# A change to a kernel

A Trainium2 kernel in raw Bass. Each change is traced through the code before it is run; then its result is given, and at the end why.

## The inputs

From the reference program:

~~~python
kernel_name = 'mk_flamingo_gated_d4_seqx_r4_f0add8'
~~~

The reference program's inputs, by name, type and shape:

~~~text
x: float32 [8, 256, 256]
ctx_768: float32 [8, 77, 192]
mask_BxS_bf1: bool [8, 256]
mask_BxS2_bf1: bool [8, 77]
g_xattn: float32 [4]
g_ffn: float32 [4]
L0_xattn_Wq: float32 [256, 128]
L0_xattn_Wk: float32 [192, 128]
L0_xattn_Wv: float32 [192, 256]
L0_xattn_W_film_in: float32 [256, 512]
L0_xattn_b_film_in: float32 [512]
L0_xattn_W_film_out: float32 [256, 512]
L0_xattn_b_film_out: float32 [512]
L0_xattn_g_norm_in: float32 [256]
L0_xattn_b_norm_in: float32 [256]
L0_xattn_g_norm_out: float32 [256]
L0_xattn_b_norm_out: float32 [256]
L0_xattn_g_ffn: float32 [256]
L0_xattn_b_ffn: float32 [256]
L0_xattn_W1: float32 [256, 1024]
L0_xattn_b1: float32 [1024]
L0_xattn_W2: float32 [1024, 256]
L0_xattn_b2: float32 [256]
L0_xattn_log_dt: float32 [256]
L0_xattn_A_re: float32 [256, 64]
L0_xattn_A_im: float32 [256, 64]
L0_xattn_C_re: float32 [256, 64]
L0_xattn_C_im: float32 [256, 64]
L0_xattn_D_skip: float32 [256]
L0_xattn_mod_gate: float32 []
L0_ffn_w_router: float32 [256, 8]
L0_ffn_w1: float32 [8, 256, 1024]
L0_ffn_b1: float32 [8, 1024]
L0_ffn_w2: float32 [8, 1024, 256]
L0_ffn_b2: float32 [8, 256]
L1_xattn_w_q: float32 [256, 1024]
L1_xattn_w_k: float32 [192, 1024]
L1_xattn_w_v: float32 [192, 1024]
L1_xattn_w_out: float32 [1024, 256]
L1_xattn_b_out: float32 [256]
L1_ffn_W1: float32 [8, 256, 1024]
L1_ffn_b1: float32 [8, 1024]
L1_ffn_W2: float32 [8, 1024, 256]
L1_ffn_b2: float32 [8, 256]
L1_ffn_Wr: float32 [256, 8]
L1_ffn_br: float32 [8]
L2_xattn_Wq: float32 [256, 1024]
L2_xattn_Wk: float32 [192, 1024]
L2_xattn_Wv: float32 [192, 1024]
L2_xattn_Wout: float32 [1024, 256]
L2_xattn_bout: float32 [256]
L2_ffn_router_w: float32 [8, 256]
L2_ffn_gate_w: float32 [8, 704, 256]
L2_ffn_up_w: float32 [8, 704, 256]
L2_ffn_down_w: float32 [8, 256, 704]
L3_xattn_Wq: float32 [256, 512]
L3_xattn_Wk: float32 [192, 512]
L3_xattn_Wv: float32 [192, 512]
L3_xattn_Wo: float32 [512, 256]
L3_xattn_bo: float32 [256]
L3_ffn_Wg: float32 [16, 256]
L3_ffn_We_gate: float32 [16, 128, 256]
L3_ffn_We_up: float32 [16, 128, 256]
L3_ffn_We_down: float32 [16, 256, 128]
L3_ffn_Ws_gate: float32 [512, 256]
L3_ffn_Ws_up: float32 [512, 256]
L3_ffn_Ws_down: float32 [256, 512]
L3_ffn_Wsg: float32 [1, 256]
~~~

## The kernel

This version passes the check below. Parts that the changes do not touch are left out, as marked.

~~~python
import math
from contextlib import ExitStack
import concourse.bass as bass
from concourse import mybir
F32 = mybir.dt.float32
F16 = mybir.dt.float16
U32 = mybir.dt.uint32
U8 = mybir.dt.uint8
ALU = mybir.AluOpType
ACT = mybir.ActivationFunctionType
X = mybir.AxisListType.X
P = 128
B, S, D = 8, 256, 256
NT = B * S // P
KD = D // P
G, DV = 77, 192
KC, CP = 2, DV // 2
GA = B * G
EPS = 1e-5
WSCALE = 64.0
INV = 1.0 / WSCALE
NEG = -1.0e30
SLOT = 4096
PIECE = 2048
# ... lines 25 to 32 left out
KROW = 384
R_GIN, R_BIN, R_GF, R_BF, R_GOUT, R_BOUT = range(6)
R_FI, R_FO, NR_ = 6, 8, 10
# ... lines 36 to 41 left out
NRC = 48 + 34
J_X0, J_F0, J_X1, J_X2, J_X3, J_SH, J_E3 = 0, 1, 2, 4, 6, 7, 8
def build(nc, a, out):
    ctx = ExitStack()
    with ctx:
        def sb(name, shape, dt=F32):
            return ctx.enter_context(nc.sbuf_tensor(name, shape, dt))
        def sem(name):
            return ctx.enter_context(nc.semaphore(name))
        x = sb("x_resid", [P, NT, D])
        xT = sb("xT", [P, 2, KD, B * S], F16)
        raw = sb("w_raw", [P, 2, PIECE])
# ... lines 54 to 56 left out
        less = sb("less", [P, 8, 8])
        tok1 = sb("token_numbers", [P, NT])
        wsp = sb("w_split", [P, 2, 2, SLOT], F16)
        ctxs = sb("ctx_split", [CP, 2, KC, GA], F16)
# ... lines 61 to 66 stand in the diff
        cst = sb("consts", [P, NCST])
        ident, iota = cst[:, 0:P], cst[:, C_IOTA:C_IOTA + 16]
        sc = sb("scalars", [P, 17])
        tg = sb("tanh_gates", [P, 8])
        wgt = sb("expert_weights", [P, NT, 17])
        st6 = sb("bn_stats", [P, NT, 6])
        mean = sb("mean", [P, NT])
        rstd = sb("rstd", [P, NT])
        sm = sb("small", [P, 8, NT])
        xn = sb("xn", [P, 4, D])
# ... lines 77 to 79 left out
        tmk = sb("text_mask", [P, NT])
# ... lines 81 to 84 left out
        ps = ctx.enter_context(nc.psum_tensor("ps", [P, 8, 512], F32))
        kdram = nc.dram_tensor("s4_kernel", [D, KROW, 2], F16, kind="Internal").ap()
        xnd = nc.dram_tensor("normed_rows", [B * S, D], F32, kind="Internal").ap()
        xacc = nc.dram_tensor("residual_rows", [B * S + TROWS, D], F32, kind="Internal").ap()
        wd = [nc.dram_tensor(f"split_experts_{l}", [8, P, (N1[l] + N2[l]) // 2], F32, kind="Internal").ap() for l in range(3)]
        class Area:
            def __init__(self, at=0):
                self.at = at
            def f32(self, *dims):
                n = math.prod(dims)
                v = arena[:, self.at:self.at + n]
                self.at += n
                assert self.at <= ARENA, self.at
                return shaped(v, dims)
            def f16(self, *dims):
                n = math.prod(dims)
                v = arena[:, self.at:self.at + n // 2].bitcast(F16)
                self.at += n // 2
                assert self.at <= ARENA, self.at
                return shaped(v, dims)
        def shaped(v, dims):
            if len(dims) == 1:
                return v
            names = "abcde"[:len(dims)]
            return v.rearrange(f"p ({' '.join(names)}) -> p {' '.join(names)}",
                               **{n: d for n, d in zip(names, dims)})
# ... lines 111 to 126 left out
        def credit(name, n):
            s = sem(name)
            credits.append((s, n))
            return s
# ... lines 131 to 139 left out
        def mm3(out_ap, lhs, rhs, start, stop):
            pe.matmul(out_ap, lhs(0), rhs(0), start=start, stop=False)
            pe.matmul(out_ap, lhs(0), rhs(1), start=False, stop=False)
            return pe.matmul(out_ap, lhs(1), rhs(0), start=False, stop=stop)
# ... lines 144 to 148 left out
        def settled(eng):
            eng.reg_add(carrier[id(eng)], carrier[id(eng)], 1)
        def start_carrier(eng):
            eng.reg_mov(carrier[id(eng)], 0)
        class Norm:
# ... lines 154 to 156 left out
            xn, full, hi = sem("norm_tile_ready"), sem("norm_tile_transposed"), sem("norm_hi_ready")
# ... lines 158 to 183 left out
            def act_stats(self):
                act.wait_ge(self.var, self.rs + 1)
                act.activation(sm[:, 3], sm[:, 2], ACT.Sqrt, bias=eps_t[:, 0:1]).then_inc(self.std, 1)
# ... lines 187 to 189 left out
            def dve_low(self, i):
                for k in range(4):
                    t = 4 * i + k
                    dve.wait_ge(self.hi, self.rt + t + 1)
                    dve.tensor_tensor(xT[:, 1, :, bass.ds(t * P, P)], ps[:, k, 0:D].rearrange("p (c n) -> p c n", c=KD),
                                      xT[:, 0, :, bass.ds(t * P, P)], ALU.subtract).then_inc(self.free, 1)
            def dve_kept(self, i):
                for k in range(4):
                    self.normalise(self.keep[:, 4 * i + k, :], 4 * i + k).then_inc(self.xn, 1)
            def dve_tiles(self):
# ... lines 200 to 207 left out
                with dve.Fori(0, NT // 4) as i:
# ... lines 209 to 213 left out
                    for k in range(4):
                        dve.tensor_tensor(xn[:, k], xn[:, k], b, ALU.add).then_inc(self.xn, 1)
                    self.dve_low(i)
            def pe_tile(self, t, k, src):
                pe.wait_ge(self.xn, self.rt + t + 1)
# ... lines 219 to 235 left out
            def act_tiles(self):
                with act.Fori(0, NT // 4) as i:
                    for k in range(4):
# ... lines 239 to 241 left out
                        act.activation(xT[:, 0, :, bass.ds(t * P, P)], ps[:, k, 0:D].rearrange("p (c n) -> p c n", c=KD),
                                       ACT.Copy).then_inc(self.hi, 1)
# ... lines 244 to 261 left out
        class Route:
# ... lines 263 to 303 left out
            def tiles(self):
                layer, den = self.layer, self.den
# ... lines 306 to 397 left out
            def pe_part(self):
                if self.layer < 3:
                    pe.wait_ge(self.sel, self.layer + 1)
                    pe.matmul(ps[:, 5, 0:NT * 8], tri[:], self.h[:, :, 0:8], start=True, stop=True)
                    for t in range(NT - 1):
                        rest = NT - 1 - t
                        src = self.h[:, t:t + 1, 0:8].to_broadcast([P, rest, 8])
# ... lines 405 to 423 left out
            def act_part(self):
# ... lines 425 to 427 left out
                if self.layer < 3:
                    for t in range(NT):
                        if t % 4 == 0:
                            act.wait_ge(self.s_oh, 4 * self.layer + t // 4 + 1)
                        m = act.activation(self.oh_tok[:, 2 * t:2 * t + 2, :], self.oh_hi[:, 2 * t:2 * t + 2, :], ACT.Copy,
                                           scale=tok1[:, t:t + 1])
                        if t % 4 == 3:
                            m.then_inc(self.s_tk, 1)
            def dve_part(self):
# ... lines 437 to 448 left out
                m1 = self.mx[:, :, 0:1].to_broadcast([P, NT, ne])
                m2 = self.mx[:, :, 1:2].to_broadcast([P, NT, ne])
# ... lines 451 to 475 left out
                den = self.den[:]
# ... lines 477 to 508 left out
        NCH = B * S // TOK
# ... lines 510 to 740 left out
            def walk(self, fori, eng):
                NH = self.NH
                def body(i, k, last):
                    nxt = (i, 1) if k == 0 else (i + 1, 0)
                    for j in range(NH):
                        nx = j + self.LAG
                        if nx < NH:
                            eng.up(i, k, nx)
                        elif not last:
                            eng.up(*nxt, nx - NH)
                        eng.down(i, k, j)
                        if j == self.turn_at and not last:
                            eng.turn(*nxt)
                eng.turn(0, 0)
                for j in range(self.LAG):
                    eng.up(0, 0, j)
                eng.slot_weights()
                with fori(0, NTILE // 2) as i:
                    body(i, 0, False)
                    body(i, 1, False)
                body(NTILE // 2, 0, True)
# ... lines 762 to 1031 left out
            def walk(self, fori, eng):
                on_act = isinstance(eng, AttnACT)
                bodies, tail = (self.bodies_act, self.tail_act) if on_act else (self.bodies, self.tail)
                for e in self.first:
                    eng.event(*e, 0)
                for body in bodies[:self.h]:
                    for e in body:
                        eng.event(*e, 0)
                with fori(0, B - 1 - self.h) as i:
                    for e in bodies[self.h]:
                        eng.event(*e, i)
                for e in bodies[B - 1] + tail:
                    eng.event(*e, 0)
# ... lines 1045 to 1132 left out
        class AttnPE:
# ... lines 1134 to 1181 left out
            def pv(self, g, bk, k):
                A = self.A
                if A.merged:
                    at = 0 if k == "pvhalf" else S
                    for kc in range(5):
                        rows = A.kc[kc]
# ... lines 1188 to 1198 left out
        class AttnACT:
            def __init__(self, A):
                self.A = A
            def event(self, k, b, g, i):
# ... lines 1203 to 1210 left out
                elif k == "scores":
                    for t in range(2):
                        act.wait_ge(A.s_ar, 2 * T + t + 1)
                        if A.merged:
                            act.activation(A.pr[:, r, t, :].rearrange("p (a n) -> p a n", a=2),
                                           ps[:, 2 * t:2 * t + 2, 0:GA // 2], ACT.Exp,
                                           scale=-1.0, bias=A.mx[:, r, t, 0:1],
                                           accum_out=A.sm[:, r, t, 0:1])
                            act.drain().then_inc(A.s_ex, 1)
                        else:
                            for h in range(4):
                                m = act.activation(A.pr[:, r, t, h, :], ps[:, 2 * r + t, h * G:(h + 1) * G], ACT.Exp,
                                                   scale=-1.0, bias=A.mx[:, r, t, h:h + 1])
                            m.then_inc(A.s_ex, 1)
                elif k == "norm":
# ... lines 1226 to 1232 left out
                    else:
                        act.activation(A.heads(r, 0), A.pr[:, r, :, :, :], ACT.Copy).then_inc(A.s_hi, 2)
        class AttnDVE:
            def __init__(self, A):
                self.A = A
            def event(self, k, b, g, i):
                A = self.A
                T, r = b * A.G + g + i * A.G, g % 2
                if k in ("kv", "k", "v", "q", "pv"):
                    key = (k, b, g)
                    dve.wait_ge(A.s_ph, A.high[key] + A.sh * i + 1)
                    for view, dst, scale in A.entry(k, b, g, i)[1] if k != "pv" else [A.odrain(g)]:
# ... lines 1245 to 1250 left out
                elif k == "low":
                    if A.merged:
                        for t in range(2):
                            dve.wait_ge(A.s_hi, 2 * T + t + 1)
                            dve.scalar_tensor_tensor(A.hl[:, r, t, 1, 0:GA], A.pr[:, r, t, :], A.sm[:, r, t, 1:2],
                                                     A.hl[:, r, t, 0, 0:GA], ALU.mult, ALU.subtract).then_inc(A.s_lo, 1)
                    else:
                        dve.wait_ge(A.s_hi, 2 * T + 2)
                        dve.tensor_tensor(A.heads(r, 1), A.pr[:, r, :, :, :], A.heads(r, 0), ALU.subtract).then_inc(A.s_lo, 2)
# ... lines 1260 to 1264 left out
            def maxima(self, T, g, r):
                A = self.A
                for t in range(2):
                    dve.wait_ge(A.s_sf, 2 * T + t + 1)
                    if A.merged:
                        src = ps[:, 2 * t:2 * t + 2, 0:GA // 2]
                        dve.tensor_reduce(A.mx[:, r, t, 0:1], src, mybir.AxisListType.XY, ALU.min).then_inc(A.s_ar, 1)
                    else:
                        src = ps[:, 2 * r + t, 0:4 * G].rearrange("p (h k) -> p h k", h=4)
                        dve.tensor_reduce(A.mx[:, r, t, :], src, X, ALU.min).then_inc(A.s_ar, 1)
            def norm(self, T, r):
                A = self.A
                dve.wait_ge(A.s_ex, 2 * T + 2 + A.cex)
                if A.merged:
                    dve.reciprocal(A.sm[:, r, :, 1:2], A.sm[:, r, :, 0:1]).then_inc(A.s_p, 1)
# ... lines 1280 to 1287 left out
        class AttnSP:
            def __init__(self, A, sp):
                self.A, self.sp = A, sp
            def run(self, between):
                A, sp = self.A, self.sp
                for T in range(B * A.G):
# ... lines 1294 to 1300 left out
                    for t in range(2):
                        sp.wait_ge(A.s_lo, 2 * T + t + 1)
# ... lines 1303 to 1346 left out
        class KGen:
# ... lines 1348 to 1365 left out
            def act_part(self):
                n = [0]
                def step(dst, src, fn, **kw):
                    n[0] += 1
                    act.wait_ge(self.s_d, n[0])
                    act.activation(dst, src, fn, **kw)
                    act.drain().then_inc(self.s_a, 1)
# ... lines 1373 to 1500 left out
        L0 = Area()
        xtext = L0.f32(NT, D)
        u = L0.f16(2, NT, D)
        ystart = L0.at
# ... lines 1505 to 1511 stand in the diff
        class Attn0:
            def __init__(self):
                ar = Area(ystart)
                self.q = ar.f16(2, S)
                self.k = ar.f16(2, H0 * G)
                self.v = ar.f16(2, D)
                self.s = ar.f32(2, H0, G)
# ... lines 1519 to 1625 stand in the diff
                                  bcast(iota, 8), ALU.add)
                dve.tensor_tensor(less[:], bcast(iota[:, 0:8], 8), iota[:, 0:8].unsqueeze(2).to_broadcast([P, 8, 8]), ALU.is_lt)
                dve.tensor_scalar(tok1[:], cst[:, C_TOK:C_TOK + NT], 1.0, None, ALU.add)
                dve.wait_ge(s_rows, N_ROWS)
                dve.tensor_copy(self.mb[:].rearrange("p a b -> p (a b)"), mk8[:])
                dve.tensor_copy(tmk[:], tm8[:])
                dve.memset(self.k[:].rearrange("p a b -> p (a b)"), 0.0)
# ... lines 1633 to 1725 stand in the diff
                        g = TR * i + par
                        act.wait_ge(self.s_tfree, g + 1)
                        src = bass.AP(tensor=kdram.tensor, offset=g * (TG * KROW * 2),
                                      ap=[[2, P], [KROW * 2, TG], [1, 2 * S]])
                        act.dma_start(tz[:, par].rearrange("p d l c -> p d (l c)"), src).then_inc(self.s_t[par], 16)
            def pe_part(self):
                with pe.Fori(0, D // TG // TR) as i:
                    for par in range(TR):
                        g = TR * i + par
                        pe.wait_ge(self.s_t[par], 16 * (i + 1))
                        pe.wait_ge(self.s_yfree, g + 1)
                        for k in range(TG):
                            d = g * TG + k
                            o = ps[:, par, k * NT:(k + 1) * NT]
                            def uu(h, a0=0, st=1):
                                return u[:, h, a0::st, bass.ds(d, 1)].rearrange("p t o -> p (t o)")
                            mm3(o, lambda h: tz[:, par, k, 0:P, h], lambda h: uu(h), True, True)
                            for a_, b_ in ((0, 0), (0, 1), (1, 0)):
                                m = pe.matmul(o[:, 1::2], tz[:, par, k, P:2 * P, a_], uu(b_, 0, 2), start=False,
# ... lines 1745 to 1781 stand in the diff
        def finish_stage():
            n = stage[0]
            prog["dve"].append(lambda: barrier(dve, 2, n))
# ... lines 1785 to 1801 left out
        def load_rows():
            act.dma_start(rows[:], a["rows"].partition_broadcast(P)).then_inc(s_rows, 16)
# ... lines 1804 to 1917 left out
        def job_pieces(job, parts):
            r = []
            for n, (src, rows_, at) in enumerate(parts):
                w = src.shape[1]
                r.append(Piece(src, rows_, w, job=job, at=at, first=n == 0, last=n == len(parts) - 1).number)
            return r
# ... lines 1924 to 1927 left out
        def expert_pieces(name, layer, cuts):
# ... lines 1929 to 1934 left out
                if layer == 2:
                    r.append(Piece(a[name + "r"][e], 64, D, dram=wd[2][e][:, 4096:4096 + D]).number)
            pieces[r[-1]].last_of_group = True
# ... lines 1938 to 1944 stand in the diff
        STREAM += expert_pieces("we0", 0, full_cuts) + [e0]
        HOOKS[e0] = job_pieces(J_X1, halves("wx1")) + job_pieces(J_X1 + 1, halves("wx1c"))
        gates[len(pieces)] = n1.stage + 1
# ... lines 1948 to 1963 left out
        def sp_piece(sp):
            def load(n):
# ... lines 1966 to 1968 left out
                sp.dma_start(raw[0:p.rows, n % 2, 0:p.n], p.src).then_inc(s_raw[n % 2], 16)
# ... lines 1970 to 1977 left out
        def pool_piece(pool):
            def split(n):
# ... lines 1980 to 1989 left out
                at = p.at if p.dram is None else 0
                to = stg[:, p.staged % 2] if p.dram is not None else wsp[0:p.rows, p.job % 2]
                height = p.rows if p.dram is None else P
                if height > p.rows:
# ... lines 1994 to 1999 stand in the diff
                pool.drain()
                for c0, c1 in blocks:
                    pool.tensor_copy(to[:, 0, at + c0:at + c1], raw[0:height, n % 2, c0:c1])
# ... lines 2003 to 2008 left out
                    pool.drain().then_inc(s_w, 1)
            return split
        tmpw = wsp[:].rearrange("p a h n -> p (a h n)").bitcast(F32)
# ... lines 2012 to 2017 stand in the diff
        def _(sp):
            sp.dma_start(cst[:], a["cst"]).then_inc(s_const, 16)
            sp.dma_start(xT[:].rearrange("p a b c -> p (a b c)")[:, 0:8 * D].bitcast(F32), a["s4"]).then_inc(s_const, 16)
            sp.dma_start(LDT, a["ldt"].partition_broadcast(P)).then_inc(s_const, 16)
            sp.dma_start(sc[:], a["sc"].partition_broadcast(P)).then_inc(s_const, 16)
            sp.dma_start(mk8[:], a["cmask"].partition_broadcast(P)).then_inc(s_const, 16)
            sp.dma_start(tm8[:], a["tmask"]).then_inc(s_const, 16)
            sp.wait_ge(s_zero, 1)
# ... lines 2026 to 2031 stand in the diff
                sp.dma_start(b2r[r:r + 1, 17 * D:20 * D], a["brow"].rearrange("(a n) -> a n", a=1)).then_inc(s_tmp, 16)
            sp.dma_start(x[:], a["x"]).then_inc(s_x, 16)
            def biases():
# ... lines 2035 to 2069 left out
        def _(pool):
# ... lines 2071 to 2073 left out
                pool.memset(spare[:, col:col + 1], 0.0).then_inc(s, n)
            pool.memset(ones[:], 1.0)
            pool.memset(eps_t[:], EPS)
            pool.memset(b2s.rearrange("p a b -> p (a b)"), 0.0)
# ... lines 2078 to 2084 stand in the diff
                i.then_inc(s_pst, 1)
                pool.wait_ge(s_pst, n_step[0])
            ch = [ctxs[:, h].rearrange("p k n -> p (k n)") for h in range(2)]
            step(pool.tensor_copy(ch[0], ctxr))
# ... lines 2089 to 2093 left out
            for r in (0, 32):
                step(pool.tensor_scalar(b2r[r:r + 1], b2r[r:r + 1], WSCALE, 1.0, ALU.mult, ALU.mult))
                step(pool.tensor_copy(b2f[r:r + 1], b2r[r:r + 1]))
            step(pool.tensor_tensor(b2f[32:33], b2r[32:33], b2f[32:33], ALU.subtract))
# ... lines 2098 to 2103 stand in the diff
                    for n in BESIDE[step_]:
                        split(n)
                elif isinstance(step_, Sorted):
                    SortedPool(step_, pool).run(lambda t: t - 3 in HOOKS[step_] and split(HOOKS[step_][t - 3]))
# ... lines 2108 to 2110 left out
        def _(_pe):
# ... lines 2112 to 2115 left out
        def _(_act):
# ... lines 2117 to 2120 left out
        def _(_dve):
# ... lines 2122 to 2129 left out
    def kp(w, rows=P):
# ... lines 2131 to 2187 left out
~~~

## The check

Each version is built for the chip and then run in the instruction-level simulator with its race detector on. The run must end, and the outputs must be finite and agree with the reference within bounds. A version can fail by a data race, a semaphore race, a deadlock, NaN or inf, wrong values, a read of memory that it has not written, or a refusal by the build. The simulator fills memory that was never written with NaN and refuses most reads of bytes that still belong to an earlier tile.

## Change 1, to the kernel above

~~~diff
--- before.py
+++ after.py
@@ -61,6 +61,7 @@
         rws = sb("router_split", [P, 2, NRC], F16)
         b1c = sb("b1_cols", [P, 136])
         b2m = sb("b2_mlp_out", [33, 4, D], F16)
+        frow = sb("film_rows", [33, 4 * D], F16)
         ones = sb("ones16", [P, P], F16)
         tri = sb("tri16", [P, P], F16)
         rev = sb("rev16", [P, P], F16)
@@ -1505,7 +1506,9 @@
         y = L0.f32(NT, D)
         rows = L0.f32(NROW)
         TG, TR = 4, 4
+        tz0 = L0.at
         tz = L0.f16(TR, TG, S, 2)
+        f0s = L0.f32(NT, D)
         H0, DH0, KTOP = 4, 32, 32
         def row(n, w=D):
             return rows[:, n * D:n * D + w]
@@ -1519,107 +1522,128 @@
                 self.w = ar.f32(2, H0, G)
                 self.m1 = ar.f32(2, H0, 8)
                 self.m2 = ar.f32(2, H0, 8)
+                self.nm = ar.f32(2, H0)
                 self.den = ar.f32(2, H0)
                 self.am = ar.f32(2, G)
                 self.amT = ar.f16(2, S)
-                self.f = xn[:, 0:2, :].rearrange("p a b -> p (a b)")
-                self.xl = xn[:, 2, :]
-                self.uh = ar.f16(2, 2, D)
                 self.mb = ar.f32(B, G)
                 assert ar.at <= ystart + NT * D
+                ar = Area(tz0)
+                self.e = ar.f32(2, H0, G)
+                self.uh = ar.f16(2, 2, D)
+                assert ar.at <= tz0 + TR * TG * S
                 self.s_z = sem("a0_zero_ready")
                 self.s_f = sem("a0_pe_done")
                 self.s_hi = sem("a0_hi_done")
                 self.s_lo = sem("a0_dve_done")
-                self.s_arg = sem("a0_exp_arg")
+                self.s_arg = sem("a0_maximum_ready")
                 self.s_ex = sem("a0_exp_done")
                 self.s_ff = sem("a0_film_full")
                 self.s_fr = credit("a0_film_free", 2)
                 self.s_u = sem("a0_u_ready")
                 self.s_r = sem("a0_u_reversed")
-                self.s_uc = credit("a0_u_copied", 2)
+                self.s_uc = credit("a0_u_copied", 1)
             def w0(self, at, n, rows_=P):
                 return lambda h: wsp[0:rows_, J_X0 % 2, h, at:at + n]
+            def walk(self, fori, step):
+                step(-1, False, False, True)
+                step(0, False, True, True)
+                with fori(0, B - 2) as i:
+                    step(i + 1, True, True, True)
+                step(B - 1, True, True, False)
+                step(B, True, False, False)
             def pe_part(self):
                 pe.wait_ge(s_w, J_X0 + 1)
                 pe.wait_ge(self.s_z, 1)
-                self.walk(pe.Fori, self.pe_batch, self.pe_film)
-            def walk(self, fori, batch, film):
-                batch(0, None)
-                with fori(0, B - 1) as i:
-                    batch(i + 1, lambda t: film(i, t))
-                for t in range(2):
-                    film(B - 1, t)
-            def pe_batch(self, i, film):
-                def cx(k):
-                    return lambda h: ctxs[:, h, k, bass.ds(i * G, G)]
-                pe.wait_ge(self.s_fr, 2 * i + 2 if film is None else 2 * i)
-                pe.wait_ge(self.s_uc, 2 * i + 2 if film is None else 2 * i)
-                for k in range(KC):
-                    mm3(ps[:, 0, 0:G], self.w0(2304 + k * P, P, CP), cx(k), k == 0, k == KC - 1)
-                for k in range(KC):
-                    mm3(ps[0:G, 1, 0:D], cx(k), self.w0(2304 + 256 + k * D, D, CP), k == 0, k == KC - 1)
-                for k in range(KD):
-                    m = mm3(ps[:, 2, 0:S], self.w0(k * P, P), lambda h: xT[:, h, k, bass.ds(i * S, S)],
-                            k == 0, k == KD - 1)
+                self.walk(pe.Fori, self.pe_step)
+            def pe_step(self, i, prev, rounds, nxt):
+                q = i + 1
+                def cx(j, k):
+                    return lambda h: ctxs[:, h, k, bass.ds(j * G, G)]
+                if rounds or prev:
+                    pe.wait_ge(self.s_lo, 3 * q)
+                if prev:
+                    for t in range(2):
+                        m = pe.transpose(ps[0:G, 4, t * P:(t + 1) * P], self.am[:, t, :], ident)
+                    for k in range(KC):
+                        m = mm3(ps[0:G, 4, S:S + D], cx(i - 1, k), self.w0(2304 + 256 + k * D, D, CP), k == 0, k == KC - 1)
+                if nxt:
+                    for k in range(KC):
+                        mm3(ps[:, 0, 0:G], self.w0(2304 + k * P, P, CP), cx(i + 1, k), k == 0, k == KC - 1)
+                    for k in range(KD):
+                        m = mm3(ps[:, 0, P:P + S], self.w0(k * P, P), lambda h: xT[:, h, k, bass.ds((i + 1) * S, S)],
+                                k == 0, k == KD - 1)
                 m.then_inc(self.s_f, 1)
-                pe.wait_ge(self.s_lo, 4 * i + 1)
-                for t in range(2):
-                    m = mm3(ps[:, 3 + t, 0:H0 * G], lambda h: self.q[:, h, t * P:(t + 1) * P],
-                            lambda h: self.k[:, h, :], True, True)
-                m.then_inc(self.s_f, 1)
-                if film:
+                pe.wait_ge(self.s_lo, 3 * q + 1)
+                if prev:
+                    for c in range(KD):
+                        m = mm3(ps[:, 5, c * S:(c + 1) * S], lambda h: self.v[0:G, h, c * P:(c + 1) * P],
+                                lambda h: self.amT[0:G, h, :], True, True)
+                    m.then_inc(self.s_f, 1 if nxt else 2)
+                if nxt:
                     for t in range(2):
-                        film(t)
-                pe.wait_ge(self.s_lo, 4 * i + 2)
-                for t in range(2):
-                    m = pe.transpose(ps[0:G, 5, t * P:(t + 1) * P], self.am[:, t, :], ident)
-                m.then_inc(self.s_f, 1)
-                pe.wait_ge(self.s_lo, 4 * i + 3)
-                for c in range(KD):
-                    m = mm3(ps[:, 6, c * S:(c + 1) * S], lambda h: self.v[0:G, h, c * P:(c + 1) * P],
-                            lambda h: self.amT[0:G, h, :], True, True)
-                m.then_inc(self.s_f, 1)
-            def pe_film(self, i, t):
-                pe.wait_ge(self.s_lo, 4 * i + 4)
-                pe.wait_ge(self.s_fr, 2 * i + t + 1)
-                for k in range(KD):
-                    m = mm3(ps[:, 7 if t == 0 else 0, :], lambda h: xT[:, h, k, bass.ds(i * S + t * P, P)],
-                            self.w0(256 + k * 2 * D, 2 * D), k == 0, k == KD - 1)
-                m.then_inc(self.s_ff, 1)
-                pe.wait_ge(self.s_u, 2 * i + t + 1)
-                pe.wait_ge(self.s_uc, 2 * i + t + 1)
-                pe.matmul(ps[:, 1 + t, :], rev[:], self.uh[:, t].rearrange("p h d -> p (h d)"),
-                          start=True, stop=True).then_inc(self.s_r, 1)
+                        m = mm3(ps[:, 2 + t, 0:H0 * G], lambda h: self.q[:, h, t * P:(t + 1) * P],
+                                lambda h: self.k[:, h, :], True, True)
+                    m.then_inc(self.s_f, 1 if prev else 2)
+                if prev:
+                    pe.wait_ge(self.s_lo, 3 * q + 2)
+                    for t in range(2):
+                        n = 2 * (i - 1) + t
+                        pe.wait_ge(self.s_fr, 2 * n + 2)
+                        for bank, at in ((6, 256), (1, 1280)):
+                            pe.matmul(ps[:, bank, :], ones[0:33, :], frow[0:33, 2 * D * (bank == 1):2 * D * (bank == 1) + 2 * D],
+                                      start=True, stop=False)
+                            for k in range(KD):
+                                m = mm3(ps[:, bank, :], lambda h: xT[:, h, k, bass.ds((i - 1) * S + t * P, P)],
+                                        self.w0(at + k * 2 * D, 2 * D), False, k == KD - 1)
+                        m.then_inc(self.s_ff, 1)
+                    for t in range(2):
+                        n = 2 * (i - 1) + t
+                        pe.wait_ge(self.s_u, n + 1)
+                        pe.wait_ge(self.s_uc, n + 1)
+                        pe.matmul(ps[:, 7, :], rev[:], self.uh[:, t].rearrange("p h d -> p (h d)"),
+                                  start=True, stop=True).then_inc(self.s_r, 1)
             def kblocks(self, h):
                 return [(self.k[DH0 * b:DH0 * (b + 1), h, b * G:(b + 1) * G], ps[DH0 * b:DH0 * (b + 1), 0, 0:G])
                         for b in range(H0)]
             def act_part(self):
                 act.wait_ge(self.s_z, 1)
-                self.walk(act.Fori, self.act_batch, self.act_film)
-            def act_batch(self, i, film):
-                act.wait_ge(self.s_f, 4 * i + 1)
-                for o, v in self.kblocks(0):
-                    act.activation(o, v, ACT.Copy, scale=INV)
-                act.activation(self.v[0:G, 0, :], ps[0:G, 1, 0:D], ACT.Copy, scale=INV)
-                act.activation(self.q[:, 0, :], ps[:, 2, 0:S], ACT.Copy, scale=INV).then_inc(self.s_hi, 1)
-                if film:
+                self.walk(act.Fori, self.act_step)
+            def act_step(self, i, prev, rounds, nxt):
+                q = i + 1
+                act.wait_ge(self.s_f, 3 * q + 1)
+                if prev:
+                    act.activation(self.amT[0:G, 0, :], ps[0:G, 4, 0:S], ACT.Copy)
+                    m = act.activation(self.v[0:G, 0, :], ps[0:G, 4, S:S + D], ACT.Copy, scale=INV)
+                if nxt:
+                    for o, v in self.kblocks(0):
+                        act.activation(o, v, ACT.Copy, scale=INV)
+                    m = act.activation(self.q[:, 0, :], ps[:, 0, P:P + S], ACT.Copy, scale=INV)
+                m.then_inc(self.s_hi, 1 if prev else 2)
+                if rounds:
+                    act.wait_ge(self.s_arg, i + 1)
                     for t in range(2):
-                        film(t)
-                act.wait_ge(self.s_arg, i + 1)
-                act.activation(self.s[:], self.s[:], ACT.Exp, scale=DH0 ** -0.5)
-                act.activation(self.w[:], self.w[:], ACT.Exp, scale=DH0 ** -0.5).then_inc(self.s_ex, 1)
-                act.wait_ge(self.s_f, 4 * i + 3)
-                act.activation(self.amT[0:G, 0, :], ps[0:G, 5, 0:S], ACT.Copy).then_inc(self.s_hi, 1)
-                act.wait_ge(self.s_f, 4 * i + 4)
+                        for h in range(H0):
+                            m = act.activation(self.e[:, t, h, :], self.s[:, t, h, :], ACT.Exp,
+                                               scale=DH0 ** -0.5, bias=self.nm[:, t, h:h + 1])
+                    m.then_inc(self.s_ex, 1)
+                if not prev:
+                    return
+                act.wait_ge(self.s_f, 3 * q + 2)
                 settled(act)
-                act.activation(xT[:, 0, :, bass.ds(i * S, S)], shaped(ps[:, 6, :], (KD, S)), ACT.Copy)\
+                act.activation(xT[:, 0, :, bass.ds((i - 1) * S, S)], shaped(ps[:, 5, :], (KD, S)), ACT.Copy)\
                     .then_inc(self.s_hi, 1)
-            def act_film(self, i, t):
-                act.wait_ge(self.s_r, 2 * i + t + 1)
-                settled(act)
-                act.activation(u[:, :, 2 * i + t, :], shaped(ps[:, 1 + t, :], (2, D)), ACT.Copy)\
-                    .then_inc(self.s_uc, 1)
+                for t in range(2):
+                    n = 2 * (i - 1) + t
+                    act.wait_ge(self.s_u, n + 1)
+                    settled(act)
+                    act.activation(f0s[:, n, :], ps[:, 1, 0:D], ACT.Copy, scale=INV).then_inc(self.s_fr, 1)
+                for t in range(2):
+                    n = 2 * (i - 1) + t
+                    act.wait_ge(self.s_r, n + 1)
+                    settled(act)
+                    act.activation(u[:, :, n, :], shaped(ps[:, 7, :], (2, D)), ACT.Copy)\
+                        .then_inc(self.s_uc, 1)
             def dve_part(self):
                 dve.tensor_tensor(iota16[:].rearrange("p (a b) -> p a b", b=16),
                                   cst[:, C_K16:C_K16 + 8].unsqueeze(2).to_broadcast([P, 8, 16]),
@@ -1633,93 +1657,92 @@
                 dve.drain()
                 dve.tensor_scalar(self.mb[:], self.mb[:], -NEG, NEG, ALU.mult, ALU.add)
                 dve.tensor_scalar(tmk[:], tmk[:], 1.0 / H0, None, ALU.mult)
-                dve.tensor_scalar(row(R_FI, 4 * D), row(R_FI, 4 * D), sc[:, 8:9], None, ALU.mult)
-                dve.drain()
-                dve.tensor_scalar(row(R_FI), row(R_FI), 1.0, None, ALU.add)
-                dve.tensor_scalar(row(R_FO), row(R_FO), 1.0, None, ALU.add)
-                dve.tensor_scalar(sm[:, 4, 1:2], sc[:, 8:9], INV, None, ALU.mult)
                 dve.drain().then_inc(self.s_z, 1)
-                self.walk(dve.Fori, self.dve_batch, self.dve_film)
-            def dve_batch(self, i, film):
-                dve.wait_ge(self.s_hi, 3 * i + 1)
-                for (o, v), (oh, _) in zip(self.kblocks(1), self.kblocks(0)):
-                    dve.scalar_tensor_tensor(o, v, INV, oh, ALU.mult, ALU.subtract)
-                dve.scalar_tensor_tensor(self.v[0:G, 1, :], ps[0:G, 1, 0:D], INV, self.v[0:G, 0, :], ALU.mult, ALU.subtract)
-                dve.scalar_tensor_tensor(self.q[:, 1, :], ps[:, 2, 0:S], INV, self.q[:, 0, :], ALU.mult, ALU.subtract)\
+                self.walk(dve.Fori, self.dve_step)
+            def dve_step(self, i, prev, rounds, nxt):
+                q = i + 1
+                if rounds:
+                    dve.wait_ge(self.s_f, 3 * q)
+                    for t in range(2):
+                        dve.tensor_tensor(self.s[:, t], shaped(ps[:, 2 + t, 0:H0 * G], (H0, G)),
+                                          self.mb[:, bass.ds(i, 1), :].to_broadcast([P, H0, G]), ALU.add)
+                    dve.drain()
+                    self.round(0)
+                dve.wait_ge(self.s_hi, 2 * q + 1)
+                if prev:
+                    dve.tensor_tensor(self.amT[0:G, 1, :], ps[0:G, 4, 0:S], self.amT[0:G, 0, :], ALU.subtract)
+                    m = dve.scalar_tensor_tensor(self.v[0:G, 1, :], ps[0:G, 4, S:S + D], INV, self.v[0:G, 0, :],
+                                                 ALU.mult, ALU.subtract)
+                if nxt:
+                    for (o, v), (oh, _) in zip(self.kblocks(1), self.kblocks(0)):
+                        dve.scalar_tensor_tensor(o, v, INV, oh, ALU.mult, ALU.subtract)
+                    m = dve.scalar_tensor_tensor(self.q[:, 1, :], ps[:, 0, P:P + S], INV, self.q[:, 0, :],
+                                                 ALU.mult, ALU.subtract)
+                m.then_inc(self.s_lo, 1 if prev else 2 if rounds else 3)
+                if rounds:
+                    self.round(1)
+                if prev:
+                    dve.wait_ge(self.s_hi, 2 * q + 2)
+                    dve.tensor_tensor(xT[:, 1, :, bass.ds((i - 1) * S, S)], shaped(ps[:, 5, :], (KD, S)),
+                                      xT[:, 0, :, bass.ds((i - 1) * S, S)], ALU.subtract).then_inc(self.s_lo, 1)
+                if rounds:
+                    self.round(2)
+                if prev:
+                    self.film(i - 1, 0)
+                if rounds:
+                    self.round(3)
+                if prev:
+                    self.film(i - 1, 1)
+                if not rounds:
+                    return
+                dve.wait_ge(self.s_ex, i + 1)
+                dve.scalar_tensor_tensor(self.e[:], self.w[:], NEG, self.e[:], ALU.is_equal, ALU.mult)
+                dve.drain()
+                dve.tensor_reduce(self.den[:], self.e[:], X, ALU.add)
+                dve.drain()
+                dve.reciprocal(self.den[:], self.den[:])
+                dve.drain()
+                dve.tensor_tensor(self.den[:], self.den[:],
+                                  tmk[:, bass.ds(2 * i, 2)].unsqueeze(2).to_broadcast([P, 2, H0]), ALU.mult)
+                dve.drain()
+                dve.tensor_tensor(self.e[:], self.e[:], self.den[:].unsqueeze(3).to_broadcast([P, 2, H0, G]), ALU.mult)
+                dve.drain()
+                dve.tensor_reduce(self.am[:], self.e[:].rearrange("p t h g -> p t g h"), X, ALU.add)\
                     .then_inc(self.s_lo, 1)
-                dve.drain()
-                dve.wait_ge(self.s_f, 4 * i + 2)
+            def round(self, r):
+                src = self.s if r == 0 else self.w
+                mx = self.m1 if r == 0 else self.m2
                 for t in range(2):
-                    dve.tensor_tensor(self.s[:, t], shaped(ps[:, 3 + t, 0:H0 * G], (H0, G)),
-                                      self.mb[:, bass.ds(i, 1), :].to_broadcast([P, H0, G]), ALU.add)
-                dve.drain()
-                for r in range(KTOP // 8):
-                    src = self.s if r == 0 else self.w
-                    mx = self.m1 if r == 0 else self.m2
-                    for t in range(2):
-                        for h in range(H0):
-                            dve.max(mx[:, t, h, :], src[:, t, h, :])
-                    dve.drain()
-                    for t in range(2):
-                        for h in range(H0):
-                            dve.match_replace(self.w[:, t, h, :], mx[:, t, h, :], src[:, t, h, :], NEG)
-                    dve.drain()
-                    if film and r < 2:
-                        film(r)
-                mx = self.m1[:, :, :, 0:1].to_broadcast([P, 2, H0, G])
-                dve.tensor_tensor(self.s[:], self.s[:], mx, ALU.subtract)
-                dve.tensor_tensor(self.w[:], self.w[:], mx, ALU.subtract)
-                dve.drain().then_inc(self.s_arg, 1)
-                dve.wait_ge(self.s_ex, i + 1)
-                dve.tensor_tensor(self.s[:], self.s[:], self.w[:], ALU.subtract)
-                dve.drain()
-                dve.tensor_reduce(self.den[:], self.s[:], X, ALU.add)
-                dve.drain()
-                dve.reciprocal(self.den[:], self.den[:])
-                dve.drain()
+                    for h in range(H0):
+                        dve.max(mx[:, t, h, :], src[:, t, h, :])
+                dve.drain()
+                if r == 0:
+                    dve.tensor_scalar(self.nm[:], self.m1[:, :, :, 0], -DH0 ** -0.5, None, ALU.mult).then_inc(self.s_arg, 1)
                 for t in range(2):
-                    dve.tensor_scalar(self.den[:, t, :], self.den[:, t, :], tmk[:, bass.ds(2 * i + t, 1)], None, ALU.mult)
-                dve.drain()
-                dve.tensor_tensor(self.s[:], self.s[:], self.den[:].unsqueeze(3).to_broadcast([P, 2, H0, G]), ALU.mult)
-                dve.drain()
-                dve.tensor_reduce(self.am[:], self.s[:].rearrange("p t h g -> p t g h"), X, ALU.add)
-                dve.drain().then_inc(self.s_lo, 1)
-                dve.wait_ge(self.s_hi, 3 * i + 2)
-                dve.tensor_tensor(self.amT[0:G, 1, :], ps[0:G, 5, 0:S], self.amT[0:G, 0, :], ALU.subtract)\
-                    .then_inc(self.s_lo, 1)
-                dve.wait_ge(self.s_hi, 3 * i + 3)
-                dve.tensor_tensor(xT[:, 1, :, bass.ds(i * S, S)], shaped(ps[:, 6, :], (KD, S)),
-                                  xT[:, 0, :, bass.ds(i * S, S)], ALU.subtract).then_inc(self.s_lo, 1)
-            def dve_film(self, i, t):
-                tt_ = 2 * i + t
-                dve.drain()
-                dve.wait_ge(self.s_ff, tt_ + 1)
-                dve.tensor_scalar(self.xl, xtext[:, tt_, :], mean[:, bass.ds(tt_, 1)], rstd[:, bass.ds(tt_, 1)],
+                    for h in range(H0):
+                        dve.match_replace(self.w[:, t, h, :], mx[:, t, h, :], src[:, t, h, :], NEG)
+                dve.drain()
+            def film(self, j, t):
+                n = 2 * j + t
+                xl, xm = xn[:, 2 * t], xn[:, 2 * t + 1]
+                dve.tensor_scalar(xl, xtext[:, n, :], mean[:, bass.ds(n, 1)], rstd[:, bass.ds(n, 1)],
                                   ALU.subtract, ALU.mult)
-                dve.scalar_tensor_tensor(self.f, ps[:, 7 if t == 0 else 0, :], sm[:, 4, 1:2], row(R_FI, 2 * D),
-                                         ALU.mult, ALU.add).then_inc(self.s_fr, 1)
-                dve.drain()
-                dve.tensor_tensor(self.xl, self.xl, row(R_GIN), ALU.mult)
-                dve.drain()
-                dve.tensor_tensor(self.xl, self.xl, row(R_BIN), ALU.add)
-                dve.drain()
-                dve.tensor_tensor(self.xl, self.xl, self.f[:, 0:D], ALU.mult)
-                dve.drain()
-                dve.tensor_tensor(self.xl, self.xl, self.f[:, D:2 * D], ALU.add)
-                dve.drain()
-                dve.tensor_copy(self.uh[:, t, 0, :], self.xl)
-                dve.drain()
-                dve.tensor_tensor(self.uh[:, t, 1, :], self.xl, self.uh[:, t, 0, :], ALU.subtract)\
-                    .then_inc(self.s_u, 1)
+                dve.drain()
+                dve.wait_ge(self.s_ff, n + 1)
+                dve.scalar_tensor_tensor(xm, ps[:, 6, 0:D], INV, xl, ALU.mult, ALU.mult)
+                dve.scalar_tensor_tensor(xtext[:, n, :], ps[:, 1, D:2 * D], INV, xtext[:, n, :], ALU.mult, ALU.add)
+                dve.drain()
+                dve.scalar_tensor_tensor(xl, ps[:, 6, D:2 * D], INV, xm, ALU.mult, ALU.add).then_inc(self.s_fr, 1)
+                dve.drain()
+                dve.tensor_copy(self.uh[:, t, 0, :], xl)
+                dve.drain()
+                dve.tensor_tensor(self.uh[:, t, 1, :], xl, self.uh[:, t, 0, :], ALU.subtract).then_inc(self.s_u, 1)
         class Conv:
             def __init__(self):
                 self.s_t = [sem(f"toeplitz_loaded_{r}") for r in range(TR)]
                 self.s_tfree = credit("toeplitz_used", TR)
                 self.s_y = sem("conv_full")
                 self.s_yfree = credit("conv_bank_free", TR)
-                self.s_ff = sem("film_out_full")
-                self.s_ffree = credit("film_out_free", 2)
-                self.f = xn[:].rearrange("p a b -> p (a b)")[:, 0:2 * D]
             def act_part(self):
                 with act.Fori(0, D // TG // TR) as i:
                     for par in range(TR):
@@ -1745,37 +1768,16 @@
                                               stop=True, skip_group_check=True)
                         m.then_inc(self.s_y, 1)
                         pe.drain().then_inc(self.s_tfree, 1)
-                with pe.Fori(0, NT // 2) as i:
-                    for par in range(2):
-                        t = 2 * i + par
-                        pe.wait_ge(self.s_ffree, t + 1)
-                        for k in range(KD):
-                            m = mm3(ps[:, 4 + par, :], lambda h: xT[:, h, k, bass.ds(t * P, P)],
-                                    lambda h: wsp[:, J_X0 % 2, h, 1280 + k * 2 * D:1280 + (k + 1) * 2 * D], k == 0, k == KD - 1)
-                        m.then_inc(self.s_ff, 1)
                 pe.drain().then_inc(s_wfree, 1)
             def dve_part(self):
                 with dve.Fori(0, D // TG // TR) as i:
                     for par in range(TR):
                         g = TR * i + par
                         dve.wait_ge(self.s_y, g + 1)
-                        dve.tensor_copy(y[:, :, bass.ds(g * TG, TG)].rearrange("p t d -> p d t"),
-                                        shaped(ps[:, par, 0:TG * NT], (TG, NT))).then_inc(self.s_yfree, 1)
-                dve.drain()
-                f = self.f
-                with dve.Fori(0, NT // 2) as i:
-                    for par in range(2):
-                        t = 2 * i + par
-                        dve.wait_ge(self.s_ff, t + 1)
-                        dve.scalar_tensor_tensor(f, ps[:, 4 + par, :], sm[:, 4, 1:2], row(R_FO, 2 * D), ALU.mult, ALU.add)\
-                            .then_inc(self.s_ffree, 1)
+                        yg, fg, xg = (v[:, :, bass.ds(g * TG, TG)].rearrange("p t d -> p d t") for v in (y, f0s, xtext))
+                        dve.tensor_tensor(yg, shaped(ps[:, par, 0:TG * NT], (TG, NT)), fg, ALU.mult).then_inc(self.s_yfree, 1)
                         dve.drain()
-                        dve.tensor_tensor(y[:, t, :], y[:, t, :], f[:, 0:D], ALU.mult)
-                        dve.drain()
-                        dve.tensor_tensor(y[:, t, :], y[:, t, :], f[:, D:2 * D], ALU.add)
-                        dve.drain()
-                        dve.tensor_tensor(y[:, t, :], y[:, t, :], xtext[:, t, :], ALU.add)
-                        dve.drain()
+                        dve.tensor_tensor(yg, yg, xg, ALU.add)
         s_rows = sem("rows_loaded")
         N_CONST, N_ROWS = 16 * 8, 16
         stage = [0]
@@ -1938,7 +1940,7 @@
             return r
         HOOKS = {}
         full_cuts = [(0, 2048), (2048, 4096)]
-        STREAM = job_pieces(J_X0, [(a["wx0"][:, 0:1152], P, 0), (a["wx0"][:, 1152:2304], P, 1152), (a["wx0c"], CP, 2304)])
+        STREAM = job_pieces(J_X0, [(a["wx0"][:, 0:1280], P, 0), (a["wx0"][:, 1280:2304], P, 1280), (a["wx0c"], CP, 2304)])
         STREAM += job_pieces(J_F0, halves("wf0"))
         gates = {STREAM[-2]: 2, len(pieces): 5}
         pieces_before_experts = len(pieces)
@@ -1994,6 +1996,18 @@
                     pool.memset(raw[p.rows:P, n % 2, 0:p.n], 0.0)
                     pool.drain()
                 blocks = [(c, min(c + 1024, p.n)) for c in range(0, p.n, 1024)]
+                if n == STREAM[0]:
+                    for k in range(KD):
+                        w0, w1 = (raw[:, n % 2, 256 + 512 * k + D * j:512 + 512 * k + D * j] for j in range(2))
+                        pool.tensor_tensor(xn[:, 2 + k], w0, xn[:, 1], ALU.mult)
+                        pool.drain()
+                        pool.tensor_tensor(w1, w1, xn[:, 2 + k], ALU.add)
+                        pool.tensor_tensor(w0, w0, xn[:, 0], ALU.mult)
+                    pool.drain()
+                if n in STREAM[0:2]:
+                    v = raw[:, n % 2, p.n - 1024:p.n]
+                    pool.tensor_scalar(v, v, sc[:, 8:9], 1.0, ALU.mult, ALU.mult)
+                    pool.drain()
                 for c0, c1 in blocks:
                     v = raw[0:height, n % 2, c0:c1]
                     pool.tensor_scalar(v, v, WSCALE, 1.0, ALU.mult, ALU.mult)
@@ -2012,6 +2026,7 @@
         b2r = tmpw[0:33, 0:20 * D]
         ctxr = tmpw[0:CP, 20 * D:20 * D + KC * GA]
         rwr = tmpw[:, 20 * D + KC * GA:20 * D + KC * GA + NRC]
+        frr = tmpw[0:33, 20 * D + KC * GA + NRC:26 * D + KC * GA + NRC]
         s_tmp = sem("temporaries_loaded")
         s_zero = sem("skip_cleared")
         @block.sync
@@ -2026,6 +2041,9 @@
             sp.dma_start(dsk[0:P:16, :], a["dskip"]).then_inc(s_const, 16)
             sp.dma_start(b1c[:], a["b1"]).then_inc(s_const, 16)
             sp.dma_start(ctxr, a["ctx"]).then_inc(s_tmp, 16)
+            sp.dma_start(xn[:, 0:2].rearrange("p a b -> p (a b)"), a["rows"][0:2 * D].partition_broadcast(P)).then_inc(s_tmp, 16)
+            sp.dma_start(frr[:, 0:2 * D], a["rows"][0:2 * D].partition_broadcast(33)).then_inc(s_tmp, 16)
+            sp.dma_start(frr[:, 2 * D:6 * D], a["rows"][R_FI * D:(R_FI + 4) * D].partition_broadcast(33)).then_inc(s_tmp, 16)
             sp.dma_start(rwr, a["wr"]).then_inc(s_tmp, 16)
             for r in (0, 32):
                 sp.dma_start(b2r[r:r + 1, 0:17 * D], a["b2"]).then_inc(s_tmp, 16)
@@ -2078,7 +2096,7 @@
             pool.wait_ge(s_const, N_CONST)
             pool.tensor_copy(tri[:], cst[:, C_TRI:C_TRI + P])
             pool.tensor_copy(rev[:], cst[:, C_REV:C_REV + P])
-            pool.wait_ge(s_tmp, 96)
+            pool.wait_ge(s_tmp, 144)
             n_step = [0]
             def step(i):
                 n_step[0] += 1
@@ -2098,6 +2116,18 @@
             pool.tensor_copy(b2m[:, 0, :], b2s[:, 0, :])
             pool.tensor_copy(b2m[:, 1:4, :], b2s[:, 17:20, :])
             pool.drain().then_inc(s_cdone, 1)
+            gin, bin_, fi, fo = frr[:, 0:D], frr[:, D:2 * D], frr[:, 2 * D:4 * D], frr[:, 4 * D:6 * D]
+            step(pool.tensor_scalar(frr[:, 2 * D:6 * D], frr[:, 2 * D:6 * D], sc[0:33, 8:9], 1.0, ALU.mult, ALU.mult))
+            step(pool.tensor_scalar(fi[:, 0:D], fi[:, 0:D], 1.0, 1.0, ALU.mult, ALU.add))
+            pool.tensor_scalar(fo[:, 0:D], fo[:, 0:D], 1.0, 1.0, ALU.mult, ALU.add)
+            step(pool.tensor_tensor(bin_, bin_, fi[:, 0:D], ALU.mult))
+            pool.tensor_tensor(fi[:, D:2 * D], fi[:, D:2 * D], bin_, ALU.add)
+            step(pool.tensor_tensor(fi[:, 0:D], fi[:, 0:D], gin, ALU.mult))
+            pool.memset(frow[:], 0.0)
+            step(pool.tensor_scalar(frr[:, 2 * D:6 * D], frr[:, 2 * D:6 * D], WSCALE, 1.0, ALU.mult, ALU.mult))
+            for r in (0, 32):
+                step(pool.tensor_copy(frow[r:r + 1], frr[r:r + 1, 2 * D:6 * D]))
+            step(pool.tensor_tensor(frow[32:33], frr[32:33, 2 * D:6 * D], frow[32:33], ALU.subtract))
             split = pool_piece(pool)
             for step_ in STREAM:
                 if isinstance(step_, Attn):
~~~

### Trace

1. Hunks in order.
- `frow` [33,1024] fp16 is added (2 KiB per partition).
- `tz0` marks the start of `tz`, and `f0s` [16,256] fp32 is added to the arena after `tz`.
- Attn0: `uh` moves onto `tz`, where the new `self.e` also lies, and `nm` is added. The batch walk becomes steps -1..8 with `s_f` 3, `s_lo` 3 (2 in step 8) and `s_hi` 2 per step. Banks are 0 (k, q), 4 (amT, v), 2/3 (scores), 5 (attention out), 6/1 (film in/out) and 7 (reversed u).
- Conv: the film loop is dropped, and the drain of the conv bank multiplies by `f0s` and adds `xtext`.
- STREAM: wx0 is cut at 1280. Pool folds gain, bias and gate into the raw weights, using `xn`.
- sp: three more DMAs on `s_tmp`, wait 96→144. Pool builds `frow` from `frr`.

2. `s_f` by hand.
- Step -1 (nxt only): 1 + 2 = 3. Step 0: 1 + 2, total 6. Steps 1..6: 1+1+1. Step 7 and step 8 (no nxt): 1 + 2 each.
- ACT in step 8 waits 3*9+1 = 28 when 27 came before, and the first increment of step 8 makes 28.
- DVE in step i waits `3 * q`: step 0 needs 3, which is the end of step -1, where scores for batch 0 were issued. The counts agree.

3. `s_lo` and `s_hi`.
- `s_lo`: step -1 gives 3; step 0 gives 2 plus 1 from `am`; steps 1..7 give 1+1+1; step 8 gives 2, and nobody waits beyond that.
- PE step 1 waits 6, which includes `am` of batch 0 before its transpose.
- PE waits `3 * q + 2` before film, met only by the xT low write.
- `s_hi` is 2 in every step, and DVE waits 2q+1 and 2q+2. These hold at the first, middle and last trips.

4. Can ACT overwrite `k`/`q` while the scores read them? ACT writes after `s_f` 3q+1, put on a PE matmul that follows the previous step's scores. The Trainium skill (TensorE page) states that matmuls complete in program order, so those reads are over. DVE takes scores from banks 2/3 before it posts 3q+1, and PE rewrites them after that.

5. Bank 4 holds transposes in columns 0:256 and v in 256:512. The `start` of the v group clears bits, not data, so the finished transposes survive. Bank 0 holds k in 0:77, finished before q starts at 128. Both are sound.

6. Film banks: does ACT read bank 1 while DVE reads it?
- DVE reads bank 6 and bank 1, then finishes `uh` with `s_u`. ACT waits `s_u` n+1 before copying `ps[:, 1, 0:D]`.
- PE waits `s_fr` 2n+2. Credit 2 admits n=0; n=1 needs 4, so both DVE and ACT of n=0. DVE cannot supply two early, because its n=1 read needs `s_ff` 2.
- No collision on bank 1 or 6.

7. Possible deadlock. DVE film(1) needs `s_ff` n+2, which needs ACT's release of n, which needs `s_u` from DVE film(0), already done. ACT reaches that point after `s_arg` (round 0), `s_f` 3q+2 and the xT copy, none of which need film(1). `s_uc` with credit 1: PE n=0 needs 1; n=1 needs ACT's copy of n=0, reached after both f0s copies, and both `s_u` arrive. The chain moves.

8. `uh` and `e` on `tz`. The first Toeplitz DMA is issued on ACT after it waited `s_r` 16 (PE has read `uh`) and `s_u` 16 (DVE has finished with `uh`, and with `e` a step earlier). ACT's own writes of `e` are followed by DVE's `s_ex` wait. Size: 616 + 512 = 1128 words against 4096. The reuse is ordered.

9. Conv bank 1 after film. PE's last `s_uc` wait is 16, which is credit 1 plus 15 copies. ACT's copy n=14 follows its f0s reads of n=14 and n=15, so bank 1 is free and f0s is written before `s_y` can reach DVE. The last copy into `u` (n=15) has no printed wait in either version; the stage joins are left out.

10. Exp rewrite.
- `e = exp(scale*s - scale*max)`, multiplied by `w == NEG`. Picked keys carry NEG. Masked keys also equal NEG after fp32 absorption, but their exponent underflows to 0.
- A fully masked batch would already give den 0 in the passing code, so it does not occur.
- `nm` is written after the drained maxima and carries `s_arg`. `s` is rewritten only after `s_ex`. `m1[:, :, :, 0]` matches [P,2,4].

11. Weight fold. Piece 0 has 1280 columns: block k has gain at 256+512k and shift 256 further on. Pool adds `w0*bin` to w1 and multiplies w0 by gin, with a drain between. The gate scales `p.n - 1024:p.n`, which is 256:1280 in piece 0 and all of piece 1. PE reads 256+k*512 and 1280+k*512. Algebra: xhat·gin·(1+γ) + bin·(1+γ) + β, as before.

12. `frow`. `frr` spans 5120+1232+82 = 6434 to 7970 of 8192 words. `s_tmp` has 6+3 DMAs, and 9*16 = 144. Row 0 holds the high part, row 32 the low part, and the others are 0. The ones matmul over 33 rows adds them, scaled by 64, and INV undoes it. Columns 0:512 go to bank 6, 512:1024 to bank 1. PE waited `s_w`, posted later by Pool. Complete.

13. `xn` before Attn0. The DMA fills `xn[:, 0:2]`, and Pool reads them and writes `xn[:, 2+k]` at STREAM[0]. Does the first norm write `xn` on DVE, and is that ordered after this? `dve_tiles` writes `xn`, whereas `dve_kept` does not; which one runs first, and its waits, are left out. This stays open. Within Attn0, PE's `s_w` wait precedes everything film does to `xn`, so that part is closed.

14. Conv on DVE. The multiply takes one PSUM input and one SBUF input; a drain comes before the add. The drain after the last add is gone, so the order to the next stage rests on `barrier(dve, 2, n)`, whose body is left out. `xtext` was updated in film after its read for xl was drained. The row scalings and `sm[:, 4, 1:2]` lose their printed users along with their writers.

15. Space: `f0s` adds 16 KiB inside the arena, guarded by `assert self.at <= ARENA`; ARENA is left out, so the sum cannot be formed.

16. Weighing. Every printed count, bank and alias closes. Open are the first norm's possible use of `xn` (a data race if unordered), the barrier's drain and ARENA. The riskiest new access that closes is `uh`/`e` on `tz`, closed by `act.wait_ge(self.s_r, n + 1)` and `act.wait_ge(self.s_u, n + 1)`. The forecast is a pass, with a data race on `xn` as the main alternative.

Verdict before the run: it passes the check (chance of passing: 68 in 100).

### Result

The version passed the check. It also gave the right result on a Trainium2 chip.

## Why change 1 passed

A near version failed with a data race:

~~~text
PsumBankConflict: PSUM bank conflict (core 0): Activation READ(ps) and the earlier DVE READ(ps) both use PSUM bank 1, partitions 0-31, and nothing orders them: the earlier instruction is DVE instruction #313 and engine Activation is only synchronized with DVE instructions through #294.
[cut]
~~~

From that version to this one:

~~~diff
--- before.py
+++ after.py
@@ -1636,5 +1636,5 @@
                 for t in range(2):
                     n = 2 * (i - 1) + t
-                    act.wait_ge(self.s_ff, n + 1)
+                    act.wait_ge(self.s_u, n + 1)
                     settled(act)
                     act.activation(f0s[:, n, :], ps[:, 1, 0:D], ACT.Copy, scale=INV).then_inc(self.s_fr, 1)
~~~

The easiest place to break is PSUM bank 1 in the film steps. PE fills it once per tile. DVE reads `ps[:, 1, D:2 * D]` and ACT reads `ps[:, 1, 0:D]`. The columns are disjoint, but the PSUM skill page states that two engines on the same bank and quadrant collide, reads against reads included.

The line that keeps them apart is `act.wait_ge(self.s_u, n + 1)`. `s_u` is posted by DVE on its last `uh` write, after drains that follow its reads of banks 6 and 1. PE refills only after `pe.wait_ge(self.s_fr, 2 * n + 2)`, which needs one release from each reader of every earlier tile.

The near version waited on `self.s_ff`, which PE posts when the bank is full. That releases ACT and DVE together. Its message says so: an Activation READ and an earlier DVE READ of `ps`, both in bank 1, with ACT synchronised with DVE only through #294 while the DVE read is #313. The message does not name source lines. #313 is likely the `scalar_tensor_tensor` that adds `ps[:, 1, D:2 * D]` into `xtext`, and the ACT read is likely the `f0s` copy.

The trace in hindsight. The forecast was right. Step 6 decided it: it asked whether ACT reads bank 1 while DVE does, and closed it with the `s_u` wait, the line by which the near version differs. Recounted: `s_f` reaches 27 before step 8, `s_lo` ends at 29, `e` plus `uh` is 1128 words, `frr` ends at word 7970, `s_tmp` is 144. Steps 9 (last copy into `u`), 13 (first norm on `xn`), 14 (barrier) and 15 (ARENA) rested on left-out lines. The pass settles that the checker finds no race there and that the arena fits, but not which unseen line does it. Step 10's "so it does not occur" is inferred from the passing kernel, not printed. Step 12 did not trace the Pool cores for the row-32 operands.

To carry over. When a change lets ACT and DVE read different columns of one PSUM bank, check that one reader waits on a semaphore the other posts after its read, because a wait on PE's "bank full" semaphore releases both at once.
